# A change to a kernel

A Trainium2 kernel in raw Bass. Each change is traced through the code before it is run; then its result is given, and at the end why.

## The inputs

The reference program's inputs, by name, type and shape:

~~~text
x: float32 [6250, 256]
src: int32 [100000]
dst: int32 [100000]
L0_gnn_W: float32 [8, 256, 32]
L0_gnn_a_src: float32 [8, 32, 1]
L0_gnn_a_dst: float32 [8, 32, 1]
L0_ffn_gate_w: float32 [256, 16]
L0_ffn_gate_b: float32 [16]
L0_ffn_w1: float32 [16, 256, 512]
L0_ffn_b1: float32 [16, 512]
L0_ffn_w2: float32 [16, 512, 256]
L0_ffn_b2: float32 [16, 256]
L0_ffn_gamma: float32 [256]
L0_ffn_beta: float32 [256]
~~~

## The kernel

This version passes the check below. Parts that the changes do not touch are left out, as marked.

~~~python
from contextlib import ExitStack
import concourse.bass as bass
from concourse import mybir
from concourse.alu_op_type import AluOpType as ALU
ACT = mybir.ActivationFunctionType
AXIS_FREE = mybir.AxisListType.X
F32 = mybir.dt.float32
I32 = mybir.dt.int32
U32 = mybir.dt.uint32
P = 128
NODES = 6250
EDGES = 100000
HEADS, F_IN, F_OUT = 8, 256, 32
EXPERTS, HIDDEN, TOP_K = 16, 512, 2
# ... lines 15 to 19 left out
TILES = -(-NODES // P)
LAST_ROWS = NODES - (TILES - 1) * P
# ... lines 22 to 26 left out
ROW = F_IN + HEADS
AD = HEADS + 1
BATCH = 7
BATCHES = TILES // BATCH
SLOT_TILES = (NODES * TOP_K + EXPERTS * (P - 1)) // P
BLOCKS = EXPERTS * TILES
NO_ROW = 1 << 20
KC = F_IN // P
FC = HIDDEN // P
assert TILES % BATCH == 0 and SLOT_TILES <= P and ROW <= 512
class Marks:
    def __init__(self):
        self.at = {}
    def put(self, name, sem, value):
        assert name not in self.at, name
        self.at[name] = (sem, value)
class Queue:
    def __init__(self, marks, sem):
        self.marks, self.sem, self.count, self.items = marks, sem, 0, []
    def do(self, emit, name=None):
        if name is not None:
            self.count += 1
            self.marks.put(name, self.sem, self.count)
        self.items.append(("do", emit, self.sem if name is not None else None))
    def dma(self, emit, counter, name):
        counter[1] += 16
        if name is not None:
            self.marks.put(name, counter[0], counter[1])
        self.items.append(("dma", emit, counter[0]))
    def wait(self, *names):
        for name in names:
            self.items.append(("wait", name, None))
# ... lines 59 to 69 left out
                    ins.then_inc(sem, 16 if kind == "dma" else 1)
def build_program(nc, x, src, dst, w_gnn, a_src, a_dst, gate_w, gate_b, w1, b1, w2, b2, gamma, beta, out):
    ctx = ExitStack()
    with ctx:
        ctx.enter_context(nc.allow_non_contiguous_dma(reason="one dst per chunk, few and small"))
        def sb(name, shape, dt=F32):
            return ctx.enter_context(nc.sbuf_tensor(name, shape, dt))
        def dram(name, shape, dt=F32):
            return nc.dram_tensor(name, shape, dt, kind="Internal").ap()
        def sem(name):
            return ctx.enter_context(nc.semaphore(name))
        def counter(name):
# ... lines 82 to 88 stand in the diff
        dst_pad = dram("dst_pad", [CHUNKS * P], I32)
        slot_table = dram("slot_table", [(BLOCKS + 1) * P, 1], I32)
        region0 = sb("region0", [P, EXPERTS * KC * HIDDEN])
        region1 = sb("region1", [P, EXPERTS * FC * F_IN])
        region2 = sb("region2", [P, 7 * 1024 + 512])
        region3 = sb("region3", [P, 2 * STEPS + 24 * P])
        x_all = region0[:, 0:TILES * F_IN].rearrange("p (t f) -> p t f", f=F_IN)
        w1_sb = region0[:, :]
        w2_sb = region1[:, :]
        acc = region1[:, 0:TILES * ROW]
        acc_t = acc.rearrange("p (t c) -> p t c", c=ROW)
        over_chunks = region1[:, 0:10 * CHUNKS].rearrange("p (n c) -> p n c", c=CHUNKS)
# ... lines 101 to 103 left out
        blank = region1[0:BLOCKS // BATCH, 10 * CHUNKS:10 * CHUNKS + BATCH * P].bitcast(I32)
        behind = TILES * ROW
        def next_behind(parts, width):
            nonlocal behind
            behind += width
            return region1[0:parts, behind - width:behind]
# ... lines 110 to 115 left out
        assert behind <= EXPERTS * FC * F_IN
# ... lines 117 to 120 left out
        onehot_t = region1[:, TILES * ROW:TILES * ROW + 8 * P].rearrange("p (s m) -> p s m", m=P)
        b2_bc = region3[:, 0:EXPERTS * F_IN]
        cut = [0, TILES * EXPERTS, TILES * 8, TILES * 8, (TILES + 1) * EXPERTS]
        logits, top_v, top_i, base = [
            region3[:, sum(cut[:n + 1]):sum(cut[:n + 2])].rearrange("p (t e) -> p t e", e=e)
            for n, e in enumerate((EXPERTS, 8, 8, EXPERTS))]
# ... lines 127 to 131 left out
        ident = sb("ident", [P, P])
        before = sb("before", [P, P])
        ones = sb("ones", [P, P])
# ... lines 135 to 145 left out
        stats = sb("stats", [P, BATCH, 6])
        mean_var = sb("mean_var", [P, TILES, 2])
        var_eps = sb("var_eps", [P, TILES])
        std = sb("std", [P, TILES])
        rstd = sb("rstd", [P, TILES])
        shift = sb("shift", [P, TILES])
# ... lines 152 to 154 left out
        z = sb("z", [P, 2, GROUP, HEADS])
        cap = sb("cap", [P, 2, GROUP])
        zmax = sb("zmax", [P, 2])
        gmax = sb("gmax", [1, 2])
        late = sb("late", [P, GROUPS])
        late_min = sb("late_min", [P, 1])
# ... lines 161 to 166 stand in the diff
        chosen = sb("chosen", [P, TOP_K, BATCH, EXPERTS])
        both = sb("both", [P, BATCH, EXPERTS])
        rank = sb("rank", [P, BATCH, EXPERTS])
        picked = sb("picked", [P, TOP_K, BATCH, EXPERTS])
        pos_f = sb("pos_f", [P, TOP_K, BATCH])
        pos_i = sb("pos_i", [P, TOP_K, TILES], U32)
        dest_i = sb("dest_i", [P, TILES, TOP_K], I32)
        row_ok = sb("row_ok", [P, 1])
        weight = sb("weight", [P, TOP_K, TILES])
# ... lines 176 to 182 left out
        smalls = sb("smalls", [P, EXPERTS])
        blk_i = sb("blk_i", [P, 1], U32)
        expert_row = sb("expert_row", [1, P], I32)
        slots_i = sb("slots_i", [P, P], I32)
        slots_f = sb("slots_f", [P, P])
        dest_u = sb("dest_u", [P, P], U32)
# ... lines 189 to 195 stand in the diff
        S = Queue(marks, sem("scalar_done"))
        T = Queue(marks, sem("tensor_done"))
        G = Queue(marks, sem("pool_done"))
        D = Queue(marks, sem("sync_done"))
        def copy_s(out_, in_):
            return lambda e: e.activation(out_, in_, ACT.Copy)
        ld = {n: counter(f"ld_{n}") for n in ("dstcopy", "srccopy", "ends", "wg", "gate", "b1")}
        D.dma(lambda e: e.dma_start(dst_pad[0:EDGES].rearrange("(a b) -> a b", a=16),
                                    dst.rearrange("(a b) -> a b", a=16)), ld["dstcopy"], None)
        D.dma(lambda e: e.dma_start(src_pad[0:EDGES].rearrange("(a b) -> a b", a=16),
                                    src.rearrange("(a b) -> a b", a=16)), ld["srccopy"], None)
        D.dma(lambda e: e.dma_start(ends_i[:, 0, :], dst.rearrange("(a n) -> a n", a=1)[:, 0:EDGES:P]),
              ld["ends"], None)
        D.dma(lambda e: e.dma_start(ends_i[:, 1, 0:CHUNKS - 1],
                                    dst.rearrange("(a n) -> a n", a=1)[:, P - 1:EDGES:P]), ld["ends"], None)
        D.dma(lambda e: e.dma_start(ends_i[:, 1, CHUNKS - 1:CHUNKS],
                                    dst.rearrange("(a n) -> a n", a=1)[:, EDGES - 1:EDGES]), ld["ends"], "ends")
        for c in range(KC):
            D.dma(lambda e, c=c: e.dma_start(w_cat[:, c, 0:F_IN].rearrange("p (h o) -> p h o", o=F_OUT),
                                             w_gnn[:, c * P:(c + 1) * P, :].rearrange("h p o -> p h o")),
                  ld["wg"], None)
        for n, a in enumerate((a_src, a_dst)):
            D.dma(lambda e, n=n, a=a: e.dma_start(
                a_bc[:, n, :], a.rearrange("h o x -> (x h o)").partition_broadcast(P)), ld["wg"], "wg" if n == 1 else None)
        xl = [counter(f"ld_x{q}") for q in range(BATCHES)]
        V.do(lambda e: e.memset(x_all[:, TILES - 1, :], 0.0), "x_tail")
        for q in range(BATCHES):
            full = BATCH if q < BATCHES - 1 else BATCH - 1
            r0 = q * BATCH * P
            D.dma(lambda e, q=q, full=full, r0=r0: e.dma_start(
                x_all[:, q * BATCH:q * BATCH + full, :],
                x[r0:r0 + full * P, :].rearrange("(t p) f -> p t f", p=P)), xl[q],
                ("x", q) if full == BATCH else None)
        D.wait("x_tail")
        D.dma(lambda e: e.dma_start(x_all[0:LAST_ROWS, TILES - 1, :], x[(TILES - 1) * P:NODES, :]),
              xl[BATCHES - 1], ("x", BATCHES - 1))
        G.do(lambda e: e.memset(pad_i[:, 0:P], 0), None)
        G.do(lambda e: e.memset(pad_i[:, P:2 * P], -1), "pad")
        G.do(lambda e: e.iota(iota_row_i[:, :], [[1, P]], base=0, channel_multiplier=0))
        G.do(lambda e: e.iota(iota_col_i[:, :], [[0, 1]], base=0, channel_multiplier=1))
        G.do(lambda e: e.iota(kcol_i[:, :], [[P, STEP_BLOCKS]], base=0, channel_multiplier=1))
        G.do(lambda e: e.iota(junk.bitcast(I32), [[1, CHUNKS]], base=0, channel_multiplier=0), "iotas")
        G.do(lambda e: e.memset(blank[:, :], NO_ROW), "blank")
        G.do(lambda e: e.iota(dest_i[:, :, :], [[2 * P, TILES], [1, TOP_K]], base=0, channel_multiplier=2),
# ... lines 240 to 242 left out
        S.dma(lambda e: e.dma_start(src_pad[EDGES:].rearrange("(a n) -> a n", a=1), pad_i[:, 0:tail]),
              ld["srccopy"], "src_pad")
        S.dma(lambda e: e.dma_start(dst_pad[EDGES:].rearrange("(a n) -> a n", a=1), pad_i[:, P:P + tail]),
              ld["dstcopy"], "dst_pad")
        S.dma(lambda e: e.dma_start(gate_sb[:, :, :], gate_w.rearrange("(c p) e -> p c e", p=P)),
              ld["gate"], None)
# ... lines 249 to 255 stand in the diff
            slot_table[0:BLOCKS * P, :].rearrange("(p n) o -> p (n o)", n=BATCH * P), blank[:, :]), tb, None)
        S.dma(lambda e: e.dma_start(
            slot_table[BLOCKS * P:, :].rearrange("(a n) o -> a (n o)", a=1), blank[0:1, 0:P]), tb, "table0")
        V.wait("iotas")
        V.do(lambda e: e.tensor_copy(iota_row[:, :], iota_row_i[:, :]))
# ... lines 261 to 264 left out
        V.do(lambda e: e.tensor_scalar(ident[:, :], iota_row[:, :], iota_col[:, :], None, ALU.is_equal))
        V.do(lambda e: e.tensor_scalar(before[:, :], iota_row[:, :], iota_col[:, :], None, ALU.is_gt))
        V.do(lambda e: e.memset(ones[:, :], 1.0), "consts")
        V.do(lambda e: e.tensor_scalar(row_ok[:, :], iota_col[:, :], float(LAST_ROWS), None, ALU.is_lt))
# ... lines 269 to 272 left out
        V.do(lambda e: e.tensor_scalar(ends_i[:, :, :], ends_i[:, :, :], 7, None, ALU.arith_shift_right), "t0")
# ... lines 274 to 278 left out
        V.do(lambda e: e.scalar_tensor_tensor(row_b[:, :], row_b[:, :], 1.0, row_a[:, :], ALU.add,
                                              ALU.subtract), "t2")
        V.wait("t2")
        V.do(lambda e: e.tensor_tensor_scan(row_c[:, :], row_d[:, :], row_b[:, :], 0.0, ALU.mult, ALU.add),
# ... lines 283 to 288 left out
        for n, row in enumerate((row_c, row_d)):
            for b in range(2):
                lo, hi = b * 512, min(CHUNKS, b * 512 + 512)
                T.do(lambda e, n=n, b=b, row=row, lo=lo, hi=hi: e.matmul(
                    bank[2 * n + b][:, 0:hi - lo], ones[0:1, :], row[:, lo:hi], start=True, stop=True),
                    ("chunk_bc", n, b))
        for n, to in enumerate((first_bc, delta_bc)):
            for b in range(2):
                lo, hi = b * 512, min(CHUNKS, b * 512 + 512)
                S.wait(("chunk_bc", n, b))
                S.do(copy_s(to[:, lo:hi], bank[2 * n + b][:, 0:hi - lo]), ("chunk_sb", n, b))
        V.wait(("chunk_sb", 1, 1))
        for b in range(STEP_BLOCKS):
            V.do(lambda e, b=b: e.tensor_scalar(junk, first_bc, kcol[:, b:b + 1], 0.0, ALU.is_le, ALU.add,
                                                accum_out=step_c[:, b:b + 1]), ("count", b))
            V.wait(("count", b))
        V.do(lambda e: e.tensor_scalar(step_c[:, :], step_c[:, :], -1.0, None, ALU.add), "step_c")
        V.wait("step_c")
        V.do(lambda e: e.tensor_copy(step_ci[:, :], step_c[:, :]), "step_ci")
        for b in range(STEP_BLOCKS):
            V.do(lambda e, b=b: e.scalar_tensor_tensor(junk, iota_chunk, step_c[:, b:b + 1], delta_bc,
                                                       ALU.is_equal, ALU.mult,
                                                       accum_out=step_d[:, b:b + 1]), ("delta", b))
            V.wait(("delta", b))
        V.do(lambda e: e.tensor_tensor(step_t[:, :], step_d[:, :], kcol[:, :], ALU.add), "step_t")
        V.wait("step_t")
        V.do(lambda e: e.tensor_scalar(step_t128[:, :], step_t[:, :], float(P), None, ALU.mult))
        V.do(lambda e: e.tensor_scalar(step_tc[:, :], step_t[:, :], float(TILES - 1), None, ALU.min), "step_tc")
        T.wait("step_tc", ("chunk_sb", 1, 1))
        for n, col in enumerate((step_tc, step_t)):
            for b in range(STEP_BLOCKS):
                T.do(lambda e, n=n, b=b, col=col: e.transpose(
                    bank[2 * n + b // 4][0:1, (b % 4) * P:(b % 4 + 1) * P], col[:, b:b + 1], ident[:, :]),
# ... lines 322 to 331 left out
        rows_d = [counter(f"rows_dma{i}") for i in range(4)]
        for b in range(STEP_BLOCKS):
            if b == 0:
                G.wait("step_ci", "src_pad", "dst_pad")
            for n, table in enumerate((src_pad, dst_pad)):
                slot = 2 * (b % 2) + n
                if b >= 2:
                    G.wait(("rows_f", b - 2, n))
                G.dma(lambda e, b=b, slot=slot, table=table: e.indirect_dma_start(
                    rows_i[:, slot, :], None, table.rearrange("(c e) -> c e", e=P),
                    bass.IndirectOffsetOnAxis(step_ci[:, b:b + 1], 0)), rows_d[slot], ("rows", b, n))
        G.wait(("delta", STEP_BLOCKS - 1), "tfirst", ("chunk_bc", 1, 1), "table0")
        G.do(lambda e: e.memset(acc, 0.0), "acc0")
        for b in range(STEP_BLOCKS):
            for n in range(2):
# ... lines 347 to 362 left out
                T.do(lambda e, slot=slot: e.transpose(bank[slot][:, 0:P], rows_f[:, slot, :], ident[:, :]),
# ... lines 364 to 367 left out
                S.do(copy_s(to, bank[slot][:, 0:w]), ("rows_sb", b, n))
        tmp_a = region2[:, 7 * 1024:7 * 1024 + F_IN]
        for c in range(KC):
            for n in range(2):
                V.wait("wg")
                V.do(lambda e, c=c, n=n: e.tensor_tensor(tmp_a, w_cat[:, c, 0:F_IN], a_bc[:, n, :], ALU.mult),
                     ("wa", c, n))
                V.wait(("wa", c, n))
                V.do(lambda e, c=c, n=n: e.tensor_reduce(
                    w_cat[:, c, F_IN + HEADS * n:F_IN + HEADS * (n + 1)],
                    tmp_a.rearrange("p (h o) -> p h o", o=F_OUT), AXIS_FREE, ALU.add), ("w_cat", c, n))
# ... lines 379 to 383 left out
        h_out = [counter(f"h_out{i}") for i in range(2)]
        s_out = [counter(f"s_out{i}") for i in range(4)]
        def var_std(tag, t0, n):
            V.wait((tag, "aggr", t0 + n - 1))
            V.do(lambda e: e.tensor_scalar(var_eps[:, t0:t0 + n], mean_var[:, t0:t0 + n, 1], LN_EPS, None,
# ... lines 389 to 395 stand in the diff
            var_std(tag, t0, n)
            inv_std(tag, t0, n)
        def stats_of(tag, t, tile_ap):
            k = t % BATCH
            V.do(lambda e: e.bn_stats(stats[:, k, :], tile_ap), (tag, "stats", t))
            V.wait((tag, "stats", t))
            V.do(lambda e: e.bn_aggr(mean_var[:, t, :], stats[:, k, :]), (tag, "aggr", t))
        def many_stats(tag, t0, tile_ap):
            for t in range(t0, t0 + BATCH + 1):
                if t < t0 + BATCH:
                    V.do(lambda e, t=t: e.bn_stats(stats[:, t % BATCH, :], tile_ap(t)), (tag, "stats", t))
                if t > t0:
                    V.wait((tag, "stats", t - 1))
                    V.do(lambda e, t=t: e.bn_aggr(mean_var[:, t - 1, :], stats[:, (t - 1) % BATCH, :]),
                         (tag, "aggr", t - 1))
        H_GROUP = 4
        def a_stats(q):
            V.wait(("x", q))
            many_stats("A", q * BATCH, lambda t: x_all[:, t, :])
            rstd_of("A", q * BATCH, BATCH)
        a_stats(0)
        T.wait(("w_cat", KC - 1, 1))
        for t in range(TILES):
            q, s4 = t // BATCH, t % 4
            if t % BATCH == 3 and q + 1 < BATCHES:
# ... lines 421 to 423 left out
            V.wait(("A", "rstd", q * BATCH))
            V.do(lambda e, t=t, s4=s4: e.tensor_scalar(
                xn_buf[:, s4, :], x_all[:, t, :], mean_var[:, t, 0:1], rstd[:, t:t + 1], ALU.subtract,
                ALU.mult), ("A_xn", t))
            G.wait(("A_xn", t))
            if t >= 4:
                G.wait(("s_out", t - 4))
            G.do(lambda e, t=t, s4=s4: e.tensor_tensor(s_buf[:, s4, :], x_all[:, t, :], xn_buf[:, s4, :],
                                                       ALU.add), ("A_s", t))
            D.wait(("A_s", t))
            D.dma(lambda e, t=t, s4=s4: e.dma_start(x_plus_xn[t * P:(t + 1) * P, :], s_buf[:, s4, :]),
# ... lines 435 to 440 left out
            for c in range(KC):
                T.do(lambda e, t=t, c=c, s4=s4: e.transpose(
                    bank[t % 2][:, c * P:(c + 1) * P], xn_buf[:, s4, c * P:(c + 1) * P], ident[:, :]),
# ... lines 444 to 447 left out
            S.do(copy_s(xt_buf[:, s4, :], bank[t % 2][:, 0:F_IN]), ("A_xt", t))
            def a_matmul(t):
# ... lines 450 to 461 left out
                S.do(copy_s(h_buf[:, s8, :], bank[2 + t % 2][:, 0:ROW]), ("A_h", t))
                S.do(copy_s(tile_base[:, t, 0:HEADS], bank[2 + t % 2][:, ROW:ROW + HEADS]), ("A_ad", t))
                if t % H_GROUP == H_GROUP - 1 or t == TILES - 1:
                    g = t // H_GROUP
                    n = t % H_GROUP + 1
                    D.wait(("A_h", t))
# ... lines 468 to 474 left out
        T.wait("b1", ("A_h", TILES - 1), ("A_ad", TILES - 1))
# ... lines 476 to 482 left out
        D.wait(("A_xn", TILES - 1), ("A_s", TILES - 1))
# ... lines 484 to 495 left out
        for g in range(GROUPS):
            if g == 0:
                for i in (H_OUTS - 2, H_OUTS - 1):
                    G.wait(("h_out", i))
                G.wait(("rows_sb", STEP_BLOCKS - 1, 0))
                for t in range(TILES - 4, TILES):
                    G.wait(("s_out", t))
                G.wait(("A_mm", TILES - 1))
            if g == SLOTS - 1:
                G.wait("b1_col")
            if g >= SLOTS:
                G.wait(("agg", g - SLOTS, GROUP - 1))
# ... lines 508 to 599 left out
        def b_exp(g):
            S.wait(("max_bc", g))
            S.do(lambda e: e.activation(neg_max[:, g + 1:g + 2], bank[M_BANK][:, P + 8:P + 9], ACT.Copy,
                                        scale=-1.0), ("neg_max", g))
            S.wait(("neg_max", g), ("z_cap", g))
            S.do(lambda e: e.activation(gathered[g % SLOTS][:, :, F_IN:ROW], z[:, g % 2, :, :], ACT.Exp,
                                        bias=neg_max[:, g + 1:g + 2]), ("p", g))
            S.do(lambda e: e.activation(fall[:, g:g + 1], neg_max[:, g:g + 1], ACT.Exp, scale=-1.0,
                                        bias=neg_max[:, g + 1:g + 2]), ("fall", g))
# ... lines 609 to 615 left out
        def b_aggregate(g, js):
            for j in js:
                k = g * GROUP + j
                T.wait(("weigh", g, j // 4))
                if k >= 3:
                    T.wait(("add", (k - 3) // GROUP, (k - 3) % GROUP))
# ... lines 622 to 625 left out
        def b_add(g, js):
# ... lines 627 to 635 left out
            for j in js:
                k = g * GROUP + j
                V.wait(("agg", g, j))
                if k >= 1:
                    V.wait(("add", (k - 1) // GROUP, (k - 1) % GROUP))
                def emit(e, g=g, j=j, k=k):
# ... lines 642 to 645 left out
                    return e.tensor_tensor(rows, rows, new, ALU.add)
                V.do(emit, ("add", g, j))
# ... lines 648 to 675 left out
        LAST = ("add", GROUPS - 1, GROUP - 1)
        T.wait("tfirst", LAST)
        T.do(lambda e: e.matmul(bank[0][:, 0:GROUPS], ones[0:1, :], tfirst[:, :], start=True, stop=True),
             "tfirst_bc")
        V.wait("tfirst_bc", ("neg_max", GROUPS - 1))
        V.do(lambda e: e.tensor_scalar(late[:, :], bank[0][:, 0:GROUPS], iota_col[:, :], -FAR_BELOW,
                                       ALU.is_gt, ALU.mult), "late")
        V.wait("late")
        V.do(lambda e: e.tensor_tensor(late[:, :], late[:, :], neg_max[:, 1:GROUPS + 1], ALU.add), "late2")
# ... lines 685 to 692 left out
        T.do(lambda e: e.transpose(bank[0][0:1, 0:P], late_min[:, :], ident[:, :]), "eps_tr")
        V.wait("eps_tr")
        V.do(lambda e: e.tensor_scalar(eps_row[:, :], bank[0][0:1, 0:P], SUM_EPS, None, ALU.mult), "eps_row")
        T.wait("eps_row")
        T.do(lambda e: e.matmul(bank[1][:, 0:TILES], ones[0:1, :], eps_row[:, 0:TILES], start=True, stop=True),
# ... lines 698 to 700 left out
        V.do(lambda e: e.tensor_scalar(base[:, 0, :], iota_row[:, 0:EXPERTS], float(TILES * P), None, ALU.mult),
             "base0")
        s_all = region2[:, 0:2 * BATCH * F_IN].rearrange("p (s t f) -> p s t f", s=2, f=F_IN)
        y_all = region2[:, 2 * BATCH * F_IN:4 * BATCH * F_IN].rearrange("p (s t f) -> p s t f", s=2, f=F_IN)
        yt_buf = region2[:, 4 * BATCH * F_IN:4 * BATCH * F_IN + 2 * F_IN].rearrange("p (s f) -> p s f", f=F_IN)
        s_in = [counter(f"s_in{i}") for i in range(2)]
        y_out = [counter(f"y_out{i}") for i in range(2)]
        x1_out = [counter(f"x1_out{i}") for i in range(2)]
        table_dma = counter("table_dma")
        w2_ld = counter("ld_w2")
        w2_at = 0
        def rows_of(table, q):
            return table[q * BATCH * P:(q + 1) * BATCH * P, :].rearrange("(t p) f -> p t f", p=P)
        def c_load(q):
# ... lines 715 to 721 stand in the diff
            hv = acc_t[:, t0:t0 + BATCH, 0:F_IN].rearrange("p t (h o) -> p t h o", o=F_OUT)
            if q == 0:
                V.wait("eps", LAST)
            sums = rsum[:, t0:t0 + BATCH, :]
            V.do(lambda e: e.tensor_tensor(
                sums, acc_t[:, t0:t0 + BATCH, F_IN:ROW],
                eps_bc[:, t0:t0 + BATCH].unsqueeze(2).broadcast_to([P, BATCH, HEADS]), ALU.add), ("C_sums", q))
            V.wait(("C_sums", q))
            V.do(lambda e: e.reciprocal(sums, sums), ("C_rsum", q))
            V.wait(("C_rsum", q))
            V.do(lambda e: e.tensor_tensor(
# ... lines 733 to 742 stand in the diff
            inv_std("C", t0, BATCH)
# ... lines 744 to 759 stand in the diff
            if t >= 2:
                S.wait(("C_gate", t - 2))
            S.do(copy_s(yt_buf[:, t % 2, :], bank[4 + t % 2][:, 0:F_IN]), ("C_yt", t))
            T.wait(("C_yt", t))
            if q >= 2:
                T.wait(("C_logits", q - 2))
# ... lines 766 to 768 left out
                                                         gate_sb[:, c, :], start=(c == 0), stop=(c == KC - 1)),
                     ("C_gate", t) if c == KC - 1 else None)
        def c_norm(q):
            t0 = q * BATCH
            for t in range(t0, t0 + BATCH):
# ... lines 774 to 780 stand in the diff
                if t == 0:
                    T.wait("gate")
                if t >= 2:
                    T.wait(("C_yt", t - 2))
                for c in range(KC):
                    T.do(lambda e, t=t, c=c: e.transpose(
                        bank[4 + t % 2][:, c * P:(c + 1) * P],
                        y_all[:, q % 2, t % BATCH, c * P:(c + 1) * P], ident[:, :]),
# ... lines 789 to 792 left out
            D.wait(("C_y0", t0 + BATCH - 1))
            D.dma(lambda e: e.dma_start(rows_of(y0_rows, q), y_all[:, q % 2, :, :]), y_out[q % 2], ("y_out", q))
        def c_choose(q):
            t0 = q * BATCH
            V.wait(("C_gate", t0 + BATCH - 1))
            V.do(lambda e: e.tensor_tensor(
                logits[:, t0:t0 + BATCH, :],
                bank[2 + q % 2][:, 0:BATCH * EXPERTS].rearrange("p (t e) -> p t e", e=EXPERTS),
                gate_b_bc[:, :].unsqueeze(1).broadcast_to([P, BATCH, EXPERTS]), ALU.add), ("C_logits", q))
# ... lines 802 to 808 left out
            V.do(lambda e: e.tensor_copy(top_f[:, :, :], top_i[:, t0:t0 + BATCH, 0:TOP_K]), ("C_topf", q))
# ... lines 810 to 812 left out
            for k in range(TOP_K):
                V.do(lambda e, k=k: e.tensor_tensor(
                    chosen[:, k, :, :], iota_row[:, 0:EXPERTS].unsqueeze(1).broadcast_to([P, BATCH, EXPERTS]),
                    top_f[:, :, k:k + 1].broadcast_to([P, BATCH, EXPERTS]), ALU.is_equal), ("C_ch", q, k))
            V.wait(("C_ch", q, 1))
            V.do(lambda e: e.tensor_tensor(both[:, :, :], chosen[:, 0, :, :], chosen[:, 1, :, :], ALU.add),
                 ("C_both0", q))
            V.wait(("C_both0", q))
            if q == BATCHES - 1:
                V.do(lambda e: e.tensor_scalar(both[:, BATCH - 1, :], both[:, BATCH - 1, :], row_ok[:, :], None,
                                               ALU.mult), ("C_both", q))
# ... lines 824 to 829 left out
            T.do(lambda e: e.matmul(bank[7][:, 0:BATCH * EXPERTS], ones[:, :], flat, start=True, stop=True),
# ... lines 831 to 833 left out
        def c_slots(q):
            t0 = q * BATCH
            V.wait(("C_tot", q), "base0")
            for t in range(t0, t0 + BATCH):
# ... lines 838 to 840 left out
                V.do(lambda e, t=t, o=o: e.tensor_tensor(base[:, t + 1, :], base[:, t, :],
                                                         bank[7][:, o:o + EXPERTS], ALU.add), ("C_base", t))
            V.wait(("C_base", t0 + BATCH - 1), ("C_bef", q))
            V.do(lambda e: e.tensor_tensor(rank[:, :, :], base[:, t0:t0 + BATCH, :],
                                           bank[6][:, 0:BATCH * EXPERTS].rearrange("p (t e) -> p t e",
                                                                                   e=EXPERTS), ALU.add),
                 ("C_rank", q))
            V.wait(("C_rank", q))
            V.do(lambda e: e.tensor_tensor(picked[:, :, :, :], chosen[:, :, :, :],
                                           rank[:, :, :].unsqueeze(1).broadcast_to([P, TOP_K, BATCH, EXPERTS]),
                                           ALU.mult), ("C_pick", q))
            V.wait(("C_pick", q))
            V.do(lambda e: e.tensor_reduce(pos_f[:, :, :], picked[:, :, :, :], AXIS_FREE, ALU.add),
# ... lines 854 to 856 left out
        def c_scatter(q):
            G.wait(("C_pos", q), "table0", "dest")
            for t in range(q * BATCH, (q + 1) * BATCH):
                rows = P if t < TILES - 1 else LAST_ROWS
                for k in range(TOP_K):
                    G.dma(lambda e, t=t, k=k, rows=rows: e.indirect_dma_start(
                        slot_table, bass.IndirectOffsetOnAxis(pos_i[0:rows, k, t:t + 1], 0),
                        dest_i[0:rows, t, k:k + 1], None), table_dma,
                        ("table", t) if k == TOP_K - 1 else None)
        def c_w2(q):
            nonlocal w2_at
            done = BATCH * (q + 1)
            while w2_at < EXPERTS and ((w2_at + 1) * FC * F_IN <= done * ROW or done == TILES):
                x_ = w2_at
                D.dma(lambda e, x_=x_: e.dma_start(
                    w2_sb.rearrange("p (x c f) -> p x c f", c=FC, f=F_IN)[:, x_, :, :],
                    w2[x_, :, :].rearrange("(c p) f -> p c f", p=P)), w2_ld,
                    "w2" if x_ == EXPERTS - 1 else None)
                w2_at += 1
# ... lines 876 to 892 stand in the diff
            if q + 1 < BATCHES:
                c_norm(q + 1)
            c_w2(q)
        b2_ld = counter("ld_b2")
        D.wait("gap", "d0")
        D.dma(lambda e: e.dma_start(b2_bc, b2.rearrange("x f -> (x f)").partition_broadcast(P)), b2_ld, "b2")
# ... lines 899 to 901 left out
        S.do(lambda e: e.activation(weight[:, 1, :], gap[:, :], ACT.Exp), "gap_exp")
        V.wait("gap_exp")
        V.do(lambda e: e.tensor_scalar(gap[:, :], weight[:, 1, :], 1.0, None, ALU.add), "gap1")
        V.wait("gap1")
        V.do(lambda e: e.reciprocal(weight[:, 0, :], gap[:, :]), "weight0")
        V.wait("weight0")
        V.do(lambda e: e.tensor_tensor(weight[:, 1, :], weight[:, 1, :], weight[:, 0, :], ALU.mult), "weight1")
# ... lines 909 to 911 left out
        V.do(lambda e: e.tensor_scalar(cnt_f[:, :], cnt_f[:, :], float(P - 1), None, ALU.add), "d1")
# ... lines 913 to 919 left out
        V.do(lambda e: e.tensor_tensor_scan(incl[:, :], ones[:, 0:EXPERTS], ntile[:, :], 0.0, ALU.mult,
                                            ALU.add), "d5")
        V.wait("d5")
        V.do(lambda e: e.tensor_tensor(excl[:, :], incl[:, :], ntile[:, :], ALU.subtract), "d6")
        V.do(lambda e: e.tensor_scalar(smalls[:, :], incl[:, :], iota_col[:, :], 0.0, ALU.is_le, ALU.add,
                                       accum_out=small[:, 0:1]), "d7")
        V.wait("d7", "d6")
        V.do(lambda e: e.scalar_tensor_tensor(smalls[:, :], iota_row[:, 0:EXPERTS], small[:, 0:1], excl[:, :],
                                              ALU.is_equal, ALU.mult, accum_out=small[:, 1:2]), "d8")
# ... lines 929 to 931 left out
        V.do(lambda e: e.scalar_tensor_tensor(small[:, 3:4], small[:, 0:1], float(TILES), small[:, 2:3],
                                              ALU.mult, ALU.add), "d10")
# ... lines 934 to 938 left out
        slots_d = counter("slots_dma")
        G.wait("blk", ("table", TILES - 1))
        G.dma(lambda e: e.indirect_dma_start(slots_i[:, :], None, slot_table.rearrange("(b s) o -> b (s o)", s=P),
                                             bass.IndirectOffsetOnAxis(blk_i[:, :], 0)), slots_d, "slots")
        T.wait("d12", "eps")
        T.do(lambda e: e.transpose(bank[0][0:1, 0:P], small[:, 5:6], ident[:, :]), "ex_tr")
# ... lines 945 to 949 left out
        T.do(lambda e: e.transpose(bank[1][:, 0:P], slots_f[:, :], ident[:, :]), "slots_tr")
# ... lines 951 to 955 left out
        V.do(lambda e: e.tensor_scalar(token_u[:, :], token_u[:, :], float(NODES - 1), None, ALU.min), "token")
# ... lines 957 to 969 left out
        def d_gather(j):
            if j == 0:
                G.wait("token")
                for q in (BATCHES - 2, BATCHES - 1):
                    G.wait(("y_out", q), ("x1_out", q))
            if j >= XG:
                G.wait(("D_xtr", j - XG))
# ... lines 977 to 979 left out
        def d_scatter(j):
            G.wait(("D_y", j))
# ... lines 982 to 985 left out
        def d_xtr(j):
# ... lines 987 to 996 left out
            if j >= 2:
                V.wait(("D_l1", j - 2))
# ... lines 999 to 1010 left out
        def d_weights(j):
            if j == 0:
                V.wait("w1")
            if j >= 2:
                V.wait(("D_l1", j - 2))
# ... lines 1016 to 1020 left out
            V.do(emit, ("D_w1", j))
        def d_layer1(j):
            T.wait(("D_xt", j), ("D_w1", j))
            if j >= 2:
                T.wait(("D_ht", j - 2))
            for f in range(FC):
                for c in range(KC):
                    T.do(lambda e, f=f, c=c: e.matmul(
# ... lines 1029 to 1031 left out
                        ("D_l1", j) if f == FC - 1 and c == KC - 1 else None)
            S.wait(("D_l1", j))
            if j == 0:
                S.wait("b1_col")
            if j >= 2:
                S.wait(("D_l2", j - 2))
            load_experts(S, "b1", j)
            def emit_s(e):
                x_ = experts["b1"][j % GROUP]
                flat_b1 = b1_col[:, :, :].rearrange("p c e -> p (c e)")
                for f in range(FC):
                    ins = e.activation(hidt_buf[:, j % 2, f * P:(f + 1) * P],
                                       bank[HIDT_BANKS[j % 2]][:, f * P:(f + 1) * P], ACT.Relu,
                                       bias=flat_b1[:, bass.ds(x_ + f * EXPERTS, 1)])
                return ins
            S.do(emit_s, ("D_ht", j))
        def d_layer2(j):
            T.wait(("D_ht", j))
            if j == 0:
                T.wait("w2")
            if j >= 2:
                T.wait(("D_y", j - 2))
# ... lines 1054 to 1061 left out
            T.do(emit, ("D_l2", j))
            V.wait(("D_l2", j))
# ... lines 1064 to 1068 left out
            def emit_y(e):
                x_ = experts["b2"][j % GROUP]
                return e.tensor_tensor(y_buf[:, j % 3, :], bank[Y_BANKS[j % 2]][:, 0:F_IN],
                                       b2_bc[:, bass.ds(x_ * F_IN, F_IN)], ALU.add)
            V.do(emit_y, ("D_y", j))
# ... lines 1074 to 1078 left out
        for i in range(SLOT_TILES + 1):
            if i < SLOT_TILES:
                d_layer1(i)
            if i + 2 < SLOT_TILES:
                d_xtr(i + 2)
                d_weights(i + 2)
            if i >= 1:
                d_layer2(i - 1)
            if i + XG - 1 < SLOT_TILES:
# ... lines 1088 to 1163 stand in the diff
            D.emit(eng)
        @block.scalar
        def _(eng):
            S.emit(eng)
        @block.gpsimd
        def _(eng):
            G.emit(eng)
# ... lines 1171 to 1178 left out
def kernel(**inputs):
# ... lines 1180 to 1189 left out
    args.append(nc.dram_tensor("out", (NODES, F_IN), _mybir.dt.float32, kind="ExternalOutput").ap())
# ... lines 1191 to 1193 left out
~~~

## The check

Each version is built for the chip and then run in the instruction-level simulator with its race detector on. The run must end, and the outputs must be finite and agree with the reference within bounds. A version can fail by a data race, a semaphore race, a deadlock, NaN or inf, wrong values, a read of memory that it has not written, or a refusal by the build. The simulator fills memory that was never written with NaN and refuses most reads of bytes that still belong to an earlier tile.

## Change 1, to the kernel above

~~~diff
--- before.py
+++ after.py
@@ -82,7 +82,7 @@
             return [sem(name), 0]
         node_rows = dram("node_rows", [TILES * P, ROW])
         x_plus_xn = dram("x_plus_xn", [TILES * P, F_IN])
-        x1_beta = dram("x1_beta", [TILES * P, F_IN])
+        x1_rows = dram("x1_rows", [TILES * P, F_IN])
         y0_rows = dram("y0_rows", [TILES * P, F_IN])
         choice_rows = dram("choice_rows", [TILES * P * TOP_K, F_IN])
         src_pad = dram("src_pad", [CHUNKS * P], I32)
@@ -161,6 +161,8 @@
         eps_row = sb("eps_row", [1, P])
         eps_bc = sb("eps_bc", [P, TILES])
         rsum = sb("rsum", [P, TILES, HEADS])
+        rstd_y = sb("rstd_y", [P, TILES])
+        shift_y = sb("shift_y", [P, TILES])
         gate_sb = sb("gate_sb", [P, KC, EXPERTS])
         gate_b_bc = sb("gate_b_bc", [P, EXPERTS])
         top_f = sb("top_f", [P, BATCH, TOP_K])
@@ -189,7 +191,7 @@
         token_u = sb("token_u", [P, P], U32)
         b1_col = sb("b1_col", [P, FC, EXPERTS])
         gamma_bc = sb("gamma_bc", [P, F_IN])
-        beta_bc = sb("beta_bc", [P, F_IN])
+        beta_row = sb("beta_row", [1, F_IN])
         bank = [ctx.enter_context(nc.psum_tensor(f"bank{i}", [P, 512], F32)) for i in range(8)]
         marks = Marks()
         V = Queue(marks, sem("vector_done"))
@@ -249,7 +251,7 @@
         S.dma(lambda e: e.dma_start(gate_b_bc[:, :], gate_b.partition_broadcast(P)), ld["gate"], "gate")
         S.dma(lambda e: e.dma_start(b1_rows[:, :], b1), ld["b1"], None)
         S.dma(lambda e: e.dma_start(gamma_bc[:, :], gamma.partition_broadcast(P)), ld["b1"], None)
-        S.dma(lambda e: e.dma_start(beta_bc[:, :], beta.partition_broadcast(P)), ld["b1"], "b1")
+        S.dma(lambda e: e.dma_start(beta_row[:, :], beta.rearrange("(a n) -> a n", a=1)), ld["b1"], "b1")
         tb = counter("blank_dma")
         S.wait("blank")
         S.dma(lambda e: e.dma_start(
@@ -389,7 +391,7 @@
                                            ALU.add), (tag, "var_eps", t0))
             S.wait((tag, "var_eps", t0))
             S.do(lambda e: e.activation(std[:, t0:t0 + n], var_eps[:, t0:t0 + n], ACT.Sqrt), (tag, "std", t0))
-        def inv_std(tag, t0, n):
+        def inv_std(tag, t0, n, rstd=rstd):
             V.wait((tag, "std", t0))
             V.do(lambda e: e.reciprocal(rstd[:, t0:t0 + n], std[:, t0:t0 + n]), (tag, "rstd", t0))
         def rstd_of(tag, t0, n):
@@ -715,7 +717,7 @@
             if q < 2:
                 D.wait(("agg", GROUPS - 4 + q, GROUP - 1))
             else:
-                D.wait(("x1_out", q - 2))
+                D.wait(("x1_out", q - 2), ("C_y0", (q - 1) * BATCH - 1))
             D.dma(lambda e: e.dma_start(s_all[:, q % 2, :, :], rows_of(x_plus_xn, q)), s_in[q % 2], ("s_in", q))
         def c_residual(q):
             t0 = q * BATCH
@@ -733,10 +735,13 @@
                 hv, hv, rsum[:, t0:t0 + BATCH, :].unsqueeze(3).broadcast_to([P, BATCH, HEADS, F_OUT]),
                 ALU.mult), ("C_gat", q))
             V.wait(("C_gat", q), ("s_in", q))
-            V.do(lambda e: e.tensor_tensor(acc_t[:, t0:t0 + BATCH, 0:F_IN], acc_t[:, t0:t0 + BATCH, 0:F_IN],
+            V.do(lambda e: e.tensor_tensor(s_all[:, q % 2, :, :], acc_t[:, t0:t0 + BATCH, 0:F_IN],
                                            s_all[:, q % 2, :, :], ALU.add), ("C_x1", q))
+            D.wait(("C_x1", q))
+            D.dma(lambda e: e.dma_start(rows_of(x1_rows, q), s_all[:, q % 2, :, :]), x1_out[q % 2],
+                  ("x1_out", q))
             V.wait(("C_x1", q))
-            many_stats("C", t0, lambda t: acc_t[:, t, 0:F_IN])
+            many_stats("C", t0, lambda t: s_all[:, q % 2, t % BATCH, :])
             var_std("C", t0, BATCH)
         def c_shift(q):
             t0 = q * BATCH
@@ -744,16 +749,6 @@
             V.wait(("C", "rstd", t0))
             V.do(lambda e: e.scalar_tensor_tensor(shift[:, t0:t0 + BATCH], mean_var[:, t0:t0 + BATCH, 0], -1.0,
                                                   rstd[:, t0:t0 + BATCH], ALU.mult, ALU.mult), ("C_shift", q))
-        def c_x1_beta(q):
-            t0 = q * BATCH
-            if q == 0:
-                V.wait("b1")
-            V.do(lambda e: e.tensor_tensor(s_all[:, q % 2, :, :], acc_t[:, t0:t0 + BATCH, 0:F_IN],
-                                           beta_bc[:, :].unsqueeze(1).broadcast_to([P, BATCH, F_IN]), ALU.add),
-                 ("C_x1b", q))
-            D.wait(("C_x1b", q))
-            D.dma(lambda e: e.dma_start(rows_of(x1_beta, q), s_all[:, q % 2, :, :]), x1_out[q % 2],
-                  ("x1_out", q))
         def c_gate(t):
             q = t // BATCH
             S.wait(("C_ytr", t))
@@ -774,7 +769,7 @@
                 S.wait(("C_shift", q))
                 if q >= 2:
                     S.wait(("y_out", q - 2))
-                S.do(lambda e, t=t: e.activation(y_all[:, q % 2, t % BATCH, :], acc_t[:, t, 0:F_IN],
+                S.do(lambda e, t=t: e.activation(y_all[:, q % 2, t % BATCH, :], s_all[:, q % 2, t % BATCH, :],
                                                  ACT.Identity, bias=shift[:, t:t + 1], scale=rstd[:, t:t + 1]),
                      ("C_y0", t))
                 T.wait(("C_y0", t))
@@ -876,17 +871,15 @@
         c_load(0)
         c_load(1)
         c_residual(0)
-        c_x1_beta(0)
         c_shift(0)
         c_norm(0)
         for q in range(BATCHES):
             if q + 1 < BATCHES:
+                if q >= 1:
+                    c_load(q + 1)
                 c_residual(q + 1)
             c_choose(q)
             if q + 1 < BATCHES:
-                c_x1_beta(q + 1)
-                if q + 2 < BATCHES:
-                    c_load(q + 2)
                 c_shift(q + 1)
             c_slots(q)
             c_scatter(q)
@@ -1088,76 +1081,156 @@
                 d_gather(i + XG - 1)
             if i >= 1:
                 d_scatter(i - 1)
+        E_TILES = (2, 5, 7, 7, 7, 7, 7, 5, 2)
+        assert sum(E_TILES) == TILES and max(E_TILES) <= BATCH
+        e_first = [sum(E_TILES[:i]) for i in range(len(E_TILES))]
+        E_SLOTS = 4
         n_e = BATCH * F_IN
-        e_slot = [region0[:, s * 4 * n_e:(s + 1) * 4 * n_e] for s in range(2)]
-        e_y0 = [v[:, 0:n_e].rearrange("p (t f) -> p t f", f=F_IN) for v in e_slot]
-        e_x1 = [v[:, n_e:2 * n_e].rearrange("p (t f) -> p t f", f=F_IN) for v in e_slot]
+        e_slot = [r[:, h * 4 * n_e:(h + 1) * 4 * n_e] for r in (region0, region1) for h in range(2)]
+        e_x1 = [v[:, 0:n_e].rearrange("p (t f) -> p t f", f=F_IN) for v in e_slot]
+        e_y = [v[:, n_e:2 * n_e].rearrange("p (t f) -> p t f", f=F_IN) for v in e_slot]
         e_ch = [v[:, 2 * n_e:4 * n_e].rearrange("p (t k f) -> p t k f", k=TOP_K, f=F_IN) for v in e_slot]
-        e_in = [counter(f"e_in{i}") for i in range(2)]
-        e_chin = [counter(f"e_chin{i}") for i in range(2)]
-        out_d = [counter(f"out{i}") for i in range(2)]
-        for q in range(BATCHES):
-            s = q % 2
-            full = BATCH if q < BATCHES - 1 else BATCH - 1
-            t0 = q * BATCH
-            if q == 0:
-                D.wait(("D_l1", SLOT_TILES - 1))
-            if q >= 2:
-                D.wait(("out", q - 2), ("E_g", t0 - BATCH - 1))
-            D.dma(lambda e, q=q, s=s: e.dma_start(e_y0[s], rows_of(y0_rows, q)), e_in[s], None)
-            D.dma(lambda e, q=q, s=s: e.dma_start(e_x1[s], rows_of(x1_beta, q)), e_in[s], ("e_in", q))
-            if q == 0:
+        e_x1in = [counter(f"e_x1in{i}") for i in range(E_SLOTS)]
+        e_chin = [counter(f"e_chin{i}") for i in range(E_SLOTS)]
+        out_d = [counter(f"out{i}") for i in range(E_SLOTS)]
+        def e_load_x1(i):
+            t0, n, s = e_first[i], E_TILES[i], i % E_SLOTS
+            if i == 0:
+                D.wait(("D_w1", SLOT_TILES - 1))
+            if i == 2:
+                D.wait(("D_l2", SLOT_TILES - 1))
+            if i >= E_SLOTS:
+                D.wait(("out", i - E_SLOTS))
+            D.dma(lambda e: e.dma_start(e_x1[s][:, 0:n, :], x1_rows[t0 * P:(t0 + n) * P, :].rearrange(
+                "(t p) f -> p t f", p=P)), e_x1in[s], ("e_x1", i))
+        def e_load_choices(i):
+            t0, n, s = e_first[i], E_TILES[i], i % E_SLOTS
+            full = n if t0 + n < TILES else n - 1
+            if i == 0:
                 for j in range(SLOT_TILES - 3, SLOT_TILES):
                     D.wait(("yb_out", j))
-            D.dma(lambda e, q=q, s=s, full=full, t0=t0: e.dma_start(
+            D.dma(lambda e: e.dma_start(
                 e_ch[s][:, 0:full, :, :].rearrange("p t k f -> p t (k f)"),
                 choice_rows[t0 * P * TOP_K:(t0 + full) * P * TOP_K, :].rearrange(
                     "(t p k) f -> p t (k f)", p=P, k=TOP_K)), e_chin[s],
-                ("e_ch", q) if full == BATCH else None)
-            if full < BATCH:
-                V.wait(("E_y", t0 - BATCH - 1))
-                V.do(lambda e, s=s: e.memset(e_ch[s][:, BATCH - 1, :, :], 0.0), "e_tail")
+                ("e_ch", i) if full == n else None)
+            if full < n:
+                V.wait(("E_y", e_first[i - E_SLOTS + 1] - 1))
+                V.do(lambda e: e.memset(e_ch[s][:, n - 1, :, :], 0.0), "e_tail")
                 D.wait("e_tail")
-                D.dma(lambda e, s=s: e.dma_start(
-                    e_ch[s][0:LAST_ROWS, BATCH - 1, :, :].rearrange("p k f -> p (k f)"),
+                D.dma(lambda e: e.dma_start(
+                    e_ch[s][0:LAST_ROWS, n - 1, :, :].rearrange("p k f -> p (k f)"),
                     choice_rows[(TILES - 1) * P * TOP_K:NODES * TOP_K, :].rearrange(
-                        "(p k) f -> p (k f)", k=TOP_K)), e_chin[s], ("e_ch", q))
-            V.wait(("e_in", q), ("e_ch", q), "weight1")
-            for t in range(t0, t0 + BATCH):
-                k = t % BATCH
-                y = e_y0[s][:, k, :]
-                V.do(lambda e, s=s, k=k, t=t, y=y: e.scalar_tensor_tensor(
-                    y, e_ch[s][:, k, 0, :], weight[:, 0, t:t + 1], y, ALU.mult, ALU.add), ("E_1", t))
-                V.wait(("E_1", t))
-                V.do(lambda e, s=s, k=k, t=t, y=y: e.scalar_tensor_tensor(
-                    y, e_ch[s][:, k, 1, :], weight[:, 1, t:t + 1], y, ALU.mult, ALU.add), ("E_y", t))
-                V.wait(("E_y", t))
-                stats_of("E", t, y)
-            rstd_of("E", t0, BATCH)
+                        "(p k) f -> p (k f)", k=TOP_K)), e_chin[s], ("e_ch", i))
+        def e_shift(i):
+            t0, n = e_first[i], E_TILES[i]
+            inv_std("E", t0, n, rstd_y)
             V.wait(("E", "rstd", t0))
-            V.do(lambda e, t0=t0: e.scalar_tensor_tensor(
-                shift[:, t0:t0 + BATCH], mean_var[:, t0:t0 + BATCH, 0], -1.0, rstd[:, t0:t0 + BATCH],
-                ALU.mult, ALU.mult), ("E_shift", q))
-            for t in range(t0, t0 + BATCH):
-                k = t % BATCH
-                S.wait(("E_shift", q))
-                S.do(lambda e, s=s, k=k, t=t: e.activation(
-                    e_y0[s][:, k, :], e_y0[s][:, k, :], ACT.Identity, bias=shift[:, t:t + 1],
-                    scale=rstd[:, t:t + 1]), ("E_n", t))
+            V.do(lambda e: e.scalar_tensor_tensor(
+                shift_y[:, t0:t0 + n], mean_var[:, t0:t0 + n, 0], -1.0, rstd_y[:, t0:t0 + n],
+                ALU.mult, ALU.mult), ("E_shift", i))
+        def e_y0(i):
+            t0, n, s = e_first[i], E_TILES[i], i % E_SLOTS
+            S.wait(("e_x1", i))
+            if i >= E_SLOTS:
+                S.wait(("E_mm", e_first[i - E_SLOTS + 1] - 1))
+            for k in range(n):
+                t = t0 + k
+                S.do(lambda e, k=k, t=t: e.activation(e_y[s][:, k, :], e_x1[s][:, k, :], ACT.Identity,
+                                                      bias=shift[:, t:t + 1], scale=rstd[:, t:t + 1]),
+                     ("E_y0", t))
+        def e_sum(i):
+            t0, n, s = e_first[i], E_TILES[i], i % E_SLOTS
+            V.wait(("e_ch", i), "weight1")
+            for k in range(n + 3):
+                if k < n:
+                    t = t0 + k
+                    V.wait(("E_y0", t))
+                    V.do(lambda e, k=k, t=t: e.scalar_tensor_tensor(
+                        e_y[s][:, k, :], e_ch[s][:, k, 0, :], weight[:, 0, t:t + 1], e_y[s][:, k, :],
+                        ALU.mult, ALU.add), ("E_1", t))
+                if 1 <= k <= n:
+                    t = t0 + k - 1
+                    V.wait(("E_1", t))
+                    V.do(lambda e, k=k, t=t: e.scalar_tensor_tensor(
+                        e_y[s][:, k - 1, :], e_ch[s][:, k - 1, 1, :], weight[:, 1, t:t + 1],
+                        e_y[s][:, k - 1, :], ALU.mult, ALU.add), ("E_y", t))
+                if 2 <= k <= n + 1:
+                    t = t0 + k - 2
+                    V.wait(("E_y", t))
+                    V.do(lambda e, k=k, t=t: e.bn_stats(stats[:, t % BATCH, :], e_y[s][:, k - 2, :]),
+                         ("E", "stats", t))
+                if 3 <= k:
+                    t = t0 + k - 3
+                    V.wait(("E", "stats", t))
+                    V.do(lambda e, t=t: e.bn_aggr(mean_var[:, t, :], stats[:, t % BATCH, :]),
+                         ("E", "aggr", t))
+                if k == 1 and i >= 1:
+                    e_shift(i - 1)
+        def e_finish(i):
+            t0, n, s = e_first[i], E_TILES[i], i % E_SLOTS
+            full = n if t0 + n < TILES else n - 1
+            def to_out(k):
+                t = t0 + k
+                S.wait(("E_mm", t))
+                S.do(copy_s(e_x1[s][:, k, :], bank[t % 4][:, 0:F_IN]), ("E_out", t))
+            S.wait(("E_shift", i))
+            T.wait(("e_x1", i))
+            for k in range(n):
+                t = t0 + k
+                S.do(lambda e, k=k, t=t: e.activation(
+                    e_y[s][:, k, :], e_y[s][:, k, :], ACT.Identity, bias=shift_y[:, t:t + 1],
+                    scale=rstd_y[:, t:t + 1]), ("E_n", t))
                 G.wait(("E_n", t))
-                G.do(lambda e, s=s, k=k: e.tensor_tensor(e_y0[s][:, k, :], e_y0[s][:, k, :], gamma_bc[:, :],
-                                                         ALU.mult), ("E_g0", t))
-                G.wait(("E_g0", t))
-                G.do(lambda e, s=s, k=k: e.tensor_tensor(e_y0[s][:, k, :], e_y0[s][:, k, :], e_x1[s][:, k, :],
-                                                         ALU.add), ("E_g", t))
-            S.wait(("E_g", t0 + BATCH - 1))
-            S.dma(lambda e, q=q, s=s, full=full, t0=t0: e.dma_start(
-                out[t0 * P:(t0 + full) * P, :].rearrange("(t p) f -> p t f", p=P), e_y0[s][:, 0:full, :]),
-                out_d[s], ("out", q) if full == BATCH else None)
-            if full < BATCH:
-                S.dma(lambda e, s=s: e.dma_start(out[(TILES - 1) * P:NODES, :],
-                                                 e_y0[s][0:LAST_ROWS, BATCH - 1, :]), out_d[s], ("out", q))
-        S.wait(("out", BATCHES - 2), ("out", BATCHES - 1))
+                G.do(lambda e, k=k: e.tensor_tensor(e_y[s][:, k, :], e_y[s][:, k, :], gamma_bc[:, :],
+                                                    ALU.mult), ("E_g", t))
+                if t >= 4:
+                    T.wait(("E_out", t - 4))
+                terms = ((ones[0:1, :], beta_row[:, :]), (ident[:, :], e_x1[s][:, k, :]),
+                         (ident[:, :], e_y[s][:, k, :]))
+                for m, (left, right) in enumerate(terms):
+                    if m == 2:
+                        T.wait(("E_g", t))
+                    T.do(lambda e, t=t, m=m, left=left, right=right: e.matmul(
+                        bank[t % 4][:, 0:F_IN], left, right, start=(m == 0), stop=(m == 2)),
+                        ("E_mm", t) if m == 2 else None)
+                if k >= 2:
+                    to_out(k - 2)
+            for k in range(n - 2, n):
+                to_out(k)
+            S.wait(("E_out", t0 + n - 1))
+            S.dma(lambda e: e.dma_start(
+                out[t0 * P:(t0 + full) * P, :].rearrange("(t p) f -> p t f", p=P), e_x1[s][:, 0:full, :]),
+                out_d[s], ("out", i) if full == n else None)
+            if full < n:
+                S.dma(lambda e: e.dma_start(out[(TILES - 1) * P:NODES, :], e_x1[s][0:LAST_ROWS, n - 1, :]),
+                      out_d[s], ("out", i))
+        T.wait(("D_y", SLOT_TILES - 1), ("D_y", SLOT_TILES - 2), ("D_ht", SLOT_TILES - 1))
+        LAST_E = len(E_TILES) - 1
+        for i in range(2):
+            e_load_x1(i)
+        for i in range(2):
+            e_load_choices(i)
+        for i in range(2, E_SLOTS):
+            e_load_x1(i)
+            e_load_choices(i)
+        e_y0(0)
+        e_sum(0)
+        var_std("E", 0, E_TILES[0])
+        for i in range(LAST_E + 1):
+            if i < LAST_E:
+                e_y0(i + 1)
+                e_sum(i + 1)
+            else:
+                e_shift(i)
+            e_finish(i)
+            if i < LAST_E:
+                var_std("E", e_first[i + 1], E_TILES[i + 1])
+            if i + E_SLOTS <= LAST_E:
+                e_load_x1(i + E_SLOTS)
+                e_load_choices(i + E_SLOTS)
+        for i in range(LAST_E + 1 - E_SLOTS, LAST_E + 1):
+            S.wait(("out", i))
         block = ctx.enter_context(nc.Block())
         @block.sync
         def _(eng):
~~~

### Trace

1. The diff, hunk by hunk.
- `x1_beta` in DRAM becomes `x1_rows`.
- `rstd_y` and `shift_y` are added, [P, 49] each, and `beta_bc` becomes `beta_row` [1, 256], loaded on `ld["b1"]`.
- `inv_std` takes its `rstd` as a parameter.
- `c_load` gains a wait on `C_y0`.
- `c_residual` writes x1 into `s_all` instead of `acc` and stores `x1_rows` from it. `c_x1_beta` goes, taking `V.wait("b1")` with it.
- `c_norm` reads `s_all`, and the loop moves `c_load(q + 1)` ahead of `c_residual(q + 1)`.
- The last phase is rewritten: nine groups, four slots over `region0` and `region1`, banks 0 to 3, and 12 counters in place of 6.

2. Constants. TILES is 49, LAST_ROWS is 106 and SLOT_TILES is 14532 // 128 = 113. `E_TILES` sums to 2+5+35+5+2 = 49, and `e_first` is 0, 2, 7, 14, 21, 28, 35, 42, 47. `n_e` is 1792, so a slot is 7168 floats and two slots take 14336 of the 16384 in each region. The two new SBUF tensors hold 392 bytes a partition, and `beta_row` reserves the same bytes as `beta_bc`.

3. Can `c_load(2)` overwrite `s_all[:, 0]` while it is still read? Its readers are `C_x1`, the `x1_out` DMA, `bn_stats`, and `C_y0` for tiles 0 to 6. D waits for `("x1_out", 0)` and `("C_y0", 6)`. `C_y0` follows `C_shift`, which follows the aggregates and hence the statistics. For q = 6 the index is 5·7−1 = 34, the last tile of batch 4, the same slot. All readers are covered.

4. Does the moved load deadlock? At q = 1, D has already queued `y_out(1)`, which needs `C_y0` 13. S needs `C_shift(1)` and T's work for that batch. Of V, T needs nothing later than `C_both(q-1)`, queued earlier on V. None of these needs `s_in(2)`. The loads are 0, 1, then 2 to 6, each once. `x1_out` and `s_in` counters are raised again only after the earlier value was waited for.

5. `c_w2(q)` overwrites `acc` tiles below 7(q+1). Their reader is now `C_x1`, and D waits for `("C_x1", q)` before its store. `C_x1` follows `C_gat` and the sums. For the area behind `acc`, D still waits for `C_y0` 48 in `c_norm(6)`.

6. S now reads `s_all` in `C_y0` up to tile 48, and `region2` may be reused by phase D. V passes `C_gate` 48 in `c_choose(6)`, which follows `C_yt`, `C_ytr` and `C_y0`. G waits for `y_out` 5 and 6 at `d_gather(0)`. Both are behind the reads.

7. Slots 0 and 1 lie over `w1_sb`. D waits for `("D_w1", 112)` instead of `D_l1`. Is w1 read by T directly? The body of `d_weights` is left out, but it waits for `D_l1` j−2 and `d_layer1` waits for `D_w1` j, the shape of a two-slot copy on V. On that reading w1 is finished. Slots 2 and 3 lie over w2, and D waits for `("D_l2", 112)` first. The x1 DMA completion then releases S to write `e_y`.

8. Who orders the reads of `x1_rows` after stores 5 and 6? G waits for both before gathering. `D_w1` 112 follows `D_l1` 110, which needs `D_xt` and so those gathers. The chain reaches D.

9. PSUM: T enters after `D_y` 111 and 112 and `D_ht` 112. `D_ht` 111 and all `D_xt` were waited for by the layers. Bank t % 4 is rewritten only after `("E_out", t - 4)`. At t = 5, T may write bank 1 while S reads bank 3 or 0, so the banks differ. `start` is set on m = 0 only, each bank holds one group, and 256 fp32 columns fit. The Trainium skill's PSUM page says a first matmul clears the bits of its whole bank, which harms no other open group here.

10. Operands. `beta_row` is on partition 0 beside `ones[0:1, :]`, and T waited for `b1` before the `b1` transposes. G reads `gamma_bc` from the same counter, and `G.wait("b1_col")` comes after those transposes. G touches SBUF only.

11. Group 0: S writes `e_y` for tiles 0 and 1 from C's `shift` and `rstd`, which nothing rewrites now. V runs k = 0 to 4: E_1, E_y, statistics and aggregate, each behind its wait. `var_std` follows. `e_sum(1)` at k = 1 does `e_shift(0)`, whose `std` is queued on S before `e_y0(1)`. `e_finish(0)` on S follows `e_y0(1)`, so V can go on. `to_out` runs for k = 0 and 1 in the tail loop. No cycle.

12. `stats` slot t % 7: tile 14 reuses tile 7's. `var_std` of the group 7 to 13 waits for aggregate 13 before `e_sum(3)`. Within a group at most seven tiles are distinct.

13. Middle trip, i = 4: D waits for `("out", 0)`, which follows every `E_out`, `E_mm`, `E_g` and `E_y` of group 0. That frees all three parts of slot 0 and orders the reuse of the three counters. `e_y0(4)` waits for `E_mm` 1 as well.

14. Last group, i = 8: slot 0, t0 = 47, `full` = 1. V waits for `E_y` 27, the last tile of group 4, and this is queued after `e_sum(5)`. The memset covers all partitions of local tile 1, then D writes 106 rows. The final `out` mark counts both stores, and S waits for 5 to 8.

15. Does the identity matmul spread a NaN from rows 106 to 127 of tile 48? The x tail is zero, so x plus xn is zero there. The sum gets `eps` before the reciprocal, as for any node without edges. The `eps` lines are partly left out. Choices are zeroed. The rows are finite.

16. E_out overwrites `e_x1` in place. S waits for `E_mm` t, after T's read, and S's own read came before `E_n`. This closes.

17. Nothing found fails. The riskiest new access is the reuse of a slot, `region0` above all, closed by `D.wait(("D_w1", SLOT_TILES - 1))` at first and by `D.wait(("out", i - E_SLOTS))` later. The remaining doubt sits in unprinted lines of phase D. The forecast is a pass.

Verdict before the run: it passes the check (chance of passing: 83 in 100).

### Result

The version passed the check.

## Why change 1 passed

A near version failed with a data race:

~~~text
RaceCondition: Single-core race (core 0)
READ(region0) without proper synchronization with prior op WRITE(region0) that updates e_x1in0 to 16, but this READ only waited on e_x1in0 >= 0. The prior op is SDMA packets on HWDGE queue of SP (qSPDynamicHW) engines 0,1,2,3,4,5,6,7,8,9,10,11,12,13,14,15 (#125 on engine 0).
Prior Instruction I-265 :  SP DMACopy wait:S[vector_done]>=2808 out=[dt.float32@region0_set:[[16384, 128], [256, 2], [1, 256]]] in=[dt.float32@x1_rows_set:[[256, 128], [32768, 2], [1, 256]]] queue=qSPDynamicHW mode=Copy oob_is_err=True cce_op=AluOpType.bypass single_packet=False ant_dge_precooked=True  update:S[e_x1in0]+=16
[cut]
~~~

From that version to this one:

~~~diff
--- before.py
+++ after.py
@@ -1176,4 +1176,5 @@
                 S.do(copy_s(e_x1[s][:, k, :], bank[t % 4][:, 0:F_IN]), ("E_out", t))
             S.wait(("E_shift", i))
+            T.wait(("e_x1", i))
             for k in range(n):
                 t = t0 + k
~~~

The place most easily broken is the new TensorE read of `e_x1`. In `e_finish` the second of the `terms`, `(ident[:, :], e_x1[s][:, k, :])`, streams a tile that D's DMA wrote. `T.wait(("E_g", t))` stands only before `m == 2`, and for tile 0 `T.wait(("E_out", t - 4))` does not apply. S does wait for `("e_x1", i)` in `e_y0`, but a wait on S's queue does not hold T. So for tile 0 only `T.wait(("e_x1", i))` orders T's `m == 1` read after the load; tile 1's read already follows T's wait for `("E_g", 0)`.

The near version lacks exactly that line. Its message names a READ of `region0` that waited on `e_x1in0 >= 0`, against an SP DMA from `x1_rows` whose output pattern has a count of 2 tiles, which fits `E_TILES[0] = 2`, slot 0. The reading instruction is cut off, but the one line that differs stands in T's queue, which points to T's identity matmul for tile 0. In later groups T is already behind the load through S: `e_y0(i + 1)` is queued ahead of `e_finish(i)`, so the `E_n`, and hence `E_g`, of group i follow the wait for the next group's `e_x1`.

The rule comes from the message and agrees with the DMA skill page: data has landed only once the full 16 has arrived, and the reader must be ordered behind that.

On a chip. No chip run of this version is shown, and a pass in the simulator leaves that open.

The trace in hindsight. The forecast was right, but the deciding access was never tested. Steps 7, 9, 10 and 16 follow S's release, the banks, `beta_row` and the overwrite; none asks what orders T's first read of `e_x1` after its DMA.

Step 17 is false: "The riskiest new access is the reuse of a slot". The near run shows it is T's `m == 1` read, closed by `T.wait(("e_x1", i))`.

Step 9 is false: "while S reads bank 3 or 0". Before `m == 2` of tile 5, S may still be at `E_out` 2, bank 2; the banks still differ.

Steps 7, 8, 10 and 15 rest partly on left-out lines. The pass settles their doubts for the simulator only.

To carry over. When a change adds a matmul that reads a DMA-filled buffer directly, check that the TensorE queue itself is ordered behind that load before the first such matmul, above all in the first group, where no chain through another engine has formed yet.
